# A change to a kernel

A Trainium2 kernel in Tile. Each change is traced through the code before it is run; then its result is given, and at the end why.

## The inputs

From the reference program:

~~~python
kernel_name = 'mk_gps_d1_gnn_r16_1fc262'
~~~

The reference program's inputs, by name, type and shape:

~~~text
x: float32 [3125, 256]
src: int32 [100000]
dst: int32 [100000]
L0_gnn_theta_w: float32 [256, 256]
L0_gnn_theta_b: float32 [256]
L0_gnn_phi_w: float32 [256, 256]
L0_gnn_phi_b: float32 [256]
L0_mix_w_qkv: float32 [1536, 256]
L0_mix_w_out: float32 [256, 512]
L0_mix_b_out: float32 [256]
L0_ffn_Wr: float32 [256, 8]
L0_ffn_br: float32 [8]
L0_ffn_ln_g: float32 [8, 256]
L0_ffn_ln_b: float32 [8, 256]
L0_ffn_W1: float32 [8, 256, 1024]
L0_ffn_b1: float32 [8, 1024]
L0_ffn_W2: float32 [8, 1024, 256]
L0_ffn_b2: float32 [8, 256]
~~~

## The kernel

This version passes the check below. Parts that the changes do not touch are left out, as marked.

~~~python
from contextlib import ExitStack
import concourse.bass as bass
import concourse.tile as tile
from concourse import mybir
from concourse._compat import with_exitstack
from concourse.masks import make_identity
F32 = mybir.dt.float32
BF16 = mybir.dt.bfloat16
I32 = mybir.dt.int32
I16 = mybir.dt.int16
U32 = mybir.dt.uint32
AF = mybir.ActivationFunctionType
OP = mybir.AluOpType
AX = mybir.AxisListType
PSUM = bass.MemoryType.PSUM
DRAM = bass.MemoryType.DRAM
P = 128
N = 3125
NT = 25
NP = NT * P
TAIL = N - (NT - 1) * P
D = 256
NE = 100000
T = 782
EP = P * T
HEADS, DH = 8, 64
INNER = HEADS * DH
E = 8
H = 1024
FC = H // P
SM = 4 + FC
EPS = 1e-5
NEG = -1.0e38
GROUPS = ((12, 25), (6, 12), (1, 6), (0, 1))
STEPS = (240, 161, 228, 153)
CAPS = (512, 256, 256)
G = len(GROUPS)
# ... lines 38 to 44 stand in the diff
@with_exitstack
def gps_layer(ctx: ExitStack, tc: tile.TileContext, x, src, dst, thetaT, phiT, gbias, wq, wkvT,
              woT, bout, wr, br, small, w1, w2, b2, out):
# ... lines 48 to 53 stand in the diff
    ahead = []
    def behind(now):
        for a in now:
            for b in ahead:
                tc.add_manual_dep(a.ins, b.ins.name, mybir.DependencyInfo(
                    mybir.DependencyClass.NoSync, mybir.DependencyReason.DATA), reason="issue order")
        ahead[:] = now
        issued.extend(now)
    def gather(to, table, index):
        got = nc.gpsimd.indirect_dma_start(out=to, out_offset=None, in_=table, in_offset=row_index(index))
        behind([got])
    def scatter(*rows):
        put = []
        for table, index, of in rows:
            put.append(nc.gpsimd.indirect_dma_start(out=table, out_offset=row_index(index), in_=of, in_offset=None))
            for b in put[:-1]:
                tc.declare_no_dep(put[-1].ins, b.ins, reason="distinct rows")
        behind(put)
    b_d = dram.tile([NP, D], F32, name="b_d")
    s_d = dram.tile([EP + 1, D], F32, name="s_d")
    c_d = dram.tile([NP + P, D], F32, name="c_d")
    xs_d = [dram.tile([E * cap + 2 * P * (GROUPS[g][1] - GROUPS[g][0]), D], F32, name=f"xs_d{g}")
            for g, cap in enumerate(CAPS)]
    ys_d = [dram.tile([E * cap + 1, D], F32, name=f"ys_d{g}") for g, cap in enumerate(CAPS)]
    ident = keep.tile([P, P], F32, name="ident")
    make_identity(nc, ident)
    win = ExitStack()
    wide = win.enter_context(tc.tile_pool(name="win", bufs=WN))
    mm = win.enter_context(tc.tile_pool(name="mm", bufs=2, space=PSUM))
    early = ExitStack()
    ea = early.enter_context(tc.tile_pool(name="early", bufs=1))
    apart = ea.tile([P, P], I32, name="apart")
    nc.gpsimd.iota(apart, pattern=[[1, P]], base=0, channel_multiplier=-1)
    before = keep.tile([P, P], F32, name="before")
    nc.vector.tensor_scalar(before, apart, 0.0, None, op0=OP.is_gt)
# ... lines 89 to 96 left out
    ones = keep.tile([P, P], F32, name="ones")
    nc.vector.memset(ones, 1.0)
# ... lines 99 to 112 left out
    x_sb = keep.tile([P, NT, D], F32, name="x_sb")
# ... lines 114 to 116 left out
    carry_i = keep.tile([P, G], I32, name="carry_i")
    through = keep.tile([P, G, P], F32, name="through")
    am_w = keep.tile([P, 2, 2 * D], F32, name="am_w")
    bias = keep.tile([1, 2 * D], F32, name="bias")
    wr_sb = keep.tile([P, 2, E], F32, name="wr_sb")
    br_sb = keep.tile([1, E], F32, name="br_sb")
    b2_sb = keep.tile([E, D], F32, name="b2_sb")
    sm = keep.tile([P, SM, E], F32, name="sm")
    bad = keep.tile([P, G], F32, name="bad")
# ... lines 126 to 128 left out
    full = keep.tile([P, E], F32, name="full")
# ... lines 130 to 133 left out
    def load_x():
        nc.vector.memset(x_sb[:, NT - 1, :], 0.0)
        for i0 in range(0, NT - 1, 6):
            nc.sync.dma_start(x_sb[:, i0:i0 + 6, :], x_rows[:, i0:i0 + 6, :])
        nc.sync.dma_start(x_sb[0:TAIL, NT - 1, :], x[(NT - 1) * P:N])
    def moments(pool, of, n):
        st = pool.tile([P, nc.vector.BN_STATS_DIM], F32, name=f"st{n}")
        nc.vector.bn_stats(st, of)
        mv = pool.tile([P, nc.vector.BN_AGGR_DIM], F32, name=f"mv{n}")
        nc.vector.bn_aggr(mv, st)
        return mv[:, 0:1], mv[:, 1:2]
    def normalize(to, of, mean, rs):
        nc.vector.tensor_scalar(to, of, mean, rs, op0=OP.subtract, op1=OP.mult)
    def norm_stages(work, ps, i, wb=None, b_rows=None, held=None):
        mean, var = moments(work, x_sb[:, i, :], 0)
        rs = work.tile([P, 1], F32, name="rs")
        nc.scalar.activation(rs, var, AF.Sqrt, bias=eps)
# ... lines 151 to 153 left out
        normalize(xn, x_sb[:, i, :], mean, rs)
        tr = ps.tile([P, 2, P], F32, name="tr")
        for c in range(2):
            nc.tensor.transpose(tr[:, c, :], xn[:, c * P:(c + 1) * P], ident)
        yield
        nc.scalar.copy(xnT[:, i], tr)
        yield
        if wb is not None:
            bp = ps.tile([P, D], F32, name="bp")
# ... lines 163 to 165 left out
            if i % 5 == 0:
                held["bt"] = work.tile([P, 5, D], F32, name="bt", bufs=2)
            nc.scalar.copy(held["bt"][:, i % 5, :], bp)
            if i % 5 == 4:
                nc.sync.dma_start(b_rows[:, i - 4:i + 1, :], held["bt"])
    def skewed(pieces, stages, also):
        pieces = list(pieces)
        for k in range(len(pieces) + max(ago for _, ago in stages)):
# ... lines 174 to 178 left out
    def search(pool, work, ps, flat):
        table = flat.rearrange("(r t) -> r t", t=KEYS)
        ends = work.tile([P, 2], I32, name="ends")
        with nc.allow_non_contiguous_dma(reason="one edge of each run"):
# ... lines 183 to 188 left out
        past_p = ps.tile([P, NT, 2], F32, name="past_p")
# ... lines 190 to 194 left out
        run = pool.tile([P, NT], F32, name="run")
        nc.vector.tensor_reduce(run, past_p, AX.X, OP.add)
        keys = {}
        def fetch():
            run_i = pool.tile([P, NT], I32, name="run_i")
            nc.vector.tensor_copy(run_i, run)
# ... lines 201 to 203 left out
        return run, keys, fetch
    def places(pool, ps, run, keys, bound):
        upto = pool.tile([P, NT + 1], F32, name="upto")
        nc.vector.memset(upto[:, NT:NT + 1], 0.0)
        for i in reversed(range(NT)):
            hit = pool.tile([P, KEYS], BF16, name="hit", bufs=2)
            nc.vector.tensor_scalar(hit, keys[i], node[:, i:i + 1], 0.0, op0=OP.is_ge, op1=OP.add,
                                    accum_out=upto[:, i:i + 1])
            yield 2
        nc.vector.scalar_tensor_tensor(upto[:, 0:NT], run, float(KEYS), upto[:, 0:NT], op0=OP.mult, op1=OP.add)
        next_p = ps.tile([P, NT], F32, name="mm")
# ... lines 215 to 219 left out
        nc.vector.tensor_tensor(has, has, upto[:, 0:NT], OP.mult)
        for (i0, i1), most in bound:
            nc.vector.tensor_scalar(end_i[:, i0:i1], has[:, i0:i1], float(most), None, op0=OP.min)
    def borders(pool, ps, firsts, lasts, ok):
# ... lines 224 to 230 left out
        next_p = ps.tile([P, n], F32, name="mm")
# ... lines 232 to 236 left out
        nc.vector.tensor_scalar(to, to, ok, None, op0=OP.mult)
        valid = pool.tile([P, n], F32, name="valid")
        nc.vector.tensor_scalar(valid, fl[:, 1, 0:n], 0.0, None, op0=OP.is_ge)
        nc.vector.tensor_tensor(to, to, valid, OP.mult)
        dump = pool.tile([P, 1], F32, name="dump")
        nc.vector.tensor_scalar(dump, lane, float(DUMP), None, op0=OP.add)
        nc.vector.tensor_scalar(valid, fl[:, 1, 0:n], dump, None, op0=OP.subtract)
        nc.vector.tensor_tensor(to, to, valid, OP.mult)
        nc.vector.tensor_scalar(carry_i[:, 0:n], to, dump, None, op0=OP.add)
        new = pool.tile([P, P], F32, name="new")
        rows = pool.tile([P, 2, P], F32, name="rows")
        for g in range(n):
            rows_p = ps.tile([P, 2, P], F32, name="mm")
            for k in range(2):
                nc.tensor.transpose(rows_p[:, k, :], fl[:, k, g:g + 1].to_broadcast([P, P]), ident)
            yield 2
            if g == 0:
                nc.vector.memset(new[:, 0:1], 1.0)
            else:
                nc.vector.tensor_tensor(new[:, 0:1], rows_p[:, 0, 0:1], rows[:, 1, P - 1:P], OP.not_equal)
            rows = pool.tile([P, 2, P], F32, name="rows")
            nc.vector.tensor_copy(rows, rows_p)
            nc.vector.tensor_tensor(new[:, 1:P], rows[:, 0, 1:P], rows[:, 1, 0:P - 1], OP.not_equal)
            nc.vector.tensor_tensor(through[:, g, :], rows[:, 0, :], rows[:, 1, :], OP.not_equal)
            nc.vector.tensor_tensor(through[:, g, :], through[:, g, :], new, OP.add)
            nc.vector.tensor_scalar(through[:, g, :], through[:, g, :], NEG, None, op0=OP.mult)
    def cuts(dstI, lo, hi):
        nc.vector.tensor_tensor(cut[:, lo + 1:hi], dstI[:, lo + 1:hi], dstI[:, lo:hi - 1], OP.not_equal)
        nc.vector.tensor_scalar(cut[:, lo + 1:hi], cut[:, lo + 1:hi], NEG, None, op0=OP.mult)
    def fold(g, j, t, last):
        if last is not None:
            nc.vector.scalar_tensor_tensor(g[:, j, :], last, cut[:, t:t + 1], g[:, j, :], op0=OP.add, op1=OP.max)
        return g[:, j, :]
    def carry(pool, ps, g, last, chain):
# ... lines 271 to 293 stand in the diff
        r1 = work.tile([P, D], F32, name="r1", bufs=4)
        gather(r1, table, end_i[:, i:i + 1])
        r2 = work.tile([P, D], F32, name="r2", bufs=4)
        nc.sync.dma_start(r2, c_d[i * P:(i + 1) * P, :])
        yield 2
        am = ps.tile([P, 2 * D], F32, name="am")
# ... lines 300 to 305 stand in the diff
        yield 5
        nc.vector.tensor_max(r1, r1, r2)
        nc.vector.tensor_add(r1, r1, give[:, 0:D])
        yield 1
        nc.vector.scalar_tensor_tensor(xi, r1, 0.0, xi, op0=OP.max, op1=OP.add)
        nc.vector.tensor_add(xi, xi, give[:, D:2 * D])
        yield 1
        mean, var = moments(work, xi, 1)
        rs = work.tile([P, 2], F32, name="rs1")
        nc.vector.tensor_scalar(rs[:, 0:1], var, EPS, None, op0=OP.add)
        nc.vector.reciprocal(rs[:, 1:2], rs[:, 0:1])
        nc.vector.tensor_scalar(rs[:, 1:2], rs[:, 1:2], var, EPS, op0=OP.mult, op1=OP.add)
        nc.scalar.activation(rs, rs, AF.Sqrt)
        yield 4
        nc.vector.reciprocal(rs, rs)
        xt = work.tile([P, D], F32, name="xt")
        normalize(xt, xi, mean, rs[:, 0:1])
        nc.scalar.activation(xn2[:, i, :], xt, AF.Copy, scale=rs[:, 1:2])
        yield 3
# ... lines 325 to 330 stand in the diff
        yield 2
        lg = ps.tile([P, E], F32, name="mm")
# ... lines 333 to 338 stand in the diff
        nc.vector.max(top, logit)
        nc.vector.max_index(top_i, top, logit)
    def shares(ro, i0, i1, top, top_i, made):
        nt = i1 - i0
        s0, s1 = share[:, 0, i0:i1], share[:, 1, i0:i1]
        nc.vector.tensor_sub(s1, top[:, :, 1], top[:, :, 0])
        nc.scalar.activation(s1, s1, AF.Exp)
        yield 4
        nc.vector.tensor_scalar(s0, s1, 1.0, None, op0=OP.add)
        nc.vector.reciprocal(s0, s0)
        nc.vector.tensor_mul(s1, s1, s0)
        which = ro.tile([P, nt, 2], F32, name="which")
        nc.vector.tensor_copy(which, top_i[:, :, 0:2])
        yield 1
        pick = ro.tile([P, 2, nt, E], F32, name="pick")
        for k in range(2):
            nc.vector.tensor_tensor(pick[:, k], which[:, :, k:k + 1].to_broadcast([P, nt, E]),
                                    count[:, None, :].to_broadcast([P, nt, E]), OP.is_equal)
        made.append(pick)
    def slots(ro, ps, g, pick):
        (i0, i1), cap = GROUPS[g], CAPS[g]
        nt = i1 - i0
        took = ro.tile([P, nt, E], F32, name="took")
        nc.vector.tensor_add(took, pick[:, 0], pick[:, 1])
        if i1 == NT:
            nc.vector.tensor_scalar(took[:, nt - 1, :], took[:, nt - 1, :], real, None, op0=OP.mult)
        cnt_p = ps.tile([P, 2, nt, E], F32, name="mm")
        nc.tensor.matmul(cnt_p[:, 0], before, took, start=True, stop=True)
        nc.tensor.matmul(cnt_p[:, 1], ones, took, start=True, stop=True)
# ... lines 368 to 371 left out
        for e in range(E):
            nc.vector.tensor_tensor_scan(upto[:, e, :], ones[:, 0:nt], tot[:, e, :], 0.0, op0=OP.mult, op1=OP.add)
            yield 0.25
        nc.vector.tensor_sub(upto, upto, tot)
        rank = ro.tile([P, nt, E], F32, name="rank")
        nc.vector.tensor_tensor(rank, cnt_p[:, 0], upto.rearrange("p e i -> p i e"), OP.add)
        over = ro.tile([P, nt, E], F32, name="over")
        nc.vector.tensor_scalar(over, rank, float(cap), None, op0=OP.is_ge)
        lost = ro.tile([P, nt, E], F32, name="lost")
        nc.vector.tensor_tensor(lost, over, took, OP.mult)
        nc.vector.tensor_reduce(bad[:, 1 + g:2 + g], lost.rearrange("p i e -> p (i e)"), AX.X, OP.add)
        yield 1
        base = ro.tile([P, E], F32, name="base")
        nc.vector.tensor_scalar(base, count, float(cap), None, op0=OP.mult)
        nc.vector.tensor_tensor(rank, rank, base[:, None, :].to_broadcast([P, nt, E]), OP.add)
        dump = ro.tile([P, nt], F32, name="dump2")
        nc.vector.tensor_scalar(dump, node[:, i0:i1], float(E * cap - i0 * P), None, op0=OP.add)
        away = ro.tile([P, nt, E], F32, name="away")
        nc.vector.tensor_tensor(away, dump[:, :, None].to_broadcast([P, nt, E]), rank, OP.subtract)
        nc.vector.tensor_tensor(away, away, over, OP.mult)
        nc.vector.tensor_tensor(rank, rank, away, OP.add)
        yield 1
        mine = ro.tile([P, 2, nt, E], F32, name="mine")
        nc.vector.tensor_tensor(mine, pick, rank[:, None, :, :].to_broadcast([P, 2, nt, E]), OP.mult)
        slot_f = ro.tile([P, 2, nt], F32, name="slot_f")
        nc.vector.tensor_reduce(slot_f, mine, AX.X, OP.add)
        nc.vector.tensor_scalar(from_i[:, :, i0:i1], slot_f, float(E * cap), None, op0=OP.min)
        out2 = ro.tile([P, nt], F32, name="out2")
        nc.vector.tensor_scalar(out2, slot_f[:, 1, :], float(E * cap), float(nt * P), op0=OP.is_ge, op1=OP.mult)
        nc.vector.tensor_tensor(slot_f[:, 1, :], slot_f[:, 1, :], out2, OP.add)
# ... lines 402 to 478 stand in the diff
        nc.vector.tensor_add(full, by[:, 0, :], by[:, 1, :])
        tr = mm.tile([P, 2, P], F32, name="mm")
# ... lines 481 to 515 stand in the diff
        for _ in steps:
            pass
    ET = mybir.EngineType
    by_hand = ExitStack()
    by_hand.enter_context(tc.manual_schedule(engines={ET.PE, ET.DVE, ET.Activation, ET.SP}))
    first = ExitStack()
    work = first.enter_context(tc.tile_pool(name="first", bufs=3))
    once = first.enter_context(tc.tile_pool(name="once", bufs=1))
    ps1 = first.enter_context(tc.tile_pool(name="first_p", bufs=2, space=PSUM))
    ps0 = first.enter_context(tc.tile_pool(name="past_p", bufs=1, space=PSUM))
    wb = once.tile([P, 2, D], F32, name="wb")
    nc.scalar.dma_start(am_w[:, :, 0:D], thetaT.rearrange("(c p) o -> p c o", p=P))
    nc.scalar.dma_start(wb, phiT.rearrange("(c p) o -> p c o", p=P))
    run, keys, run_keys = search(ea, once, ps0, dst)
    load_x()
    nc.vector.tensor_sub(wb, wb, am_w[:, :, 0:D])
    for g in range(G):
        nc.sync.dma_start(srcI[:, COL[g]:COL[g + 1]], rows_of(src, g))
        nc.sync.dma_start(dstI[:, COL[g]:COL[g + 1]], rows_of(dst, g))
    b_rows = b_d.rearrange("(i p) d -> p i d", p=P)
    b_held = {}
    skewed((norm_stages(work, ps1, i, wb, b_rows, b_held) for i in range(NT)), ((4, 5), (3, 4), (2, 3), (1, 2), (0, 0)), {8: run_keys})
    first.close()
    ea = early.enter_context(tc.tile_pool(name="early2", bufs=1))
    wkv = ea.tile([P, 2, 2 * INNER], F32, name="wkv")
    nc.scalar.dma_start(wkv, wkvT.rearrange("(c p) e -> p c e", p=P))
    mixp = early.enter_context(tc.tile_pool(name="mix", bufs=2))
    p1 = early.enter_context(tc.tile_pool(name="p1", bufs=1, space=PSUM))
    p2 = early.enter_context(tc.tile_pool(name="p2", bufs=2, space=PSUM))
# ... lines 545 to 549 left out
    def loads():
# ... lines 551 to 555 left out
        nc.scalar.dma_start(b2_sb, b2)
        nc.scalar.dma_start(sm, small)
# ... lines 558 to 562 left out
        nc.vector.tensor_add(bias[:, 0:D], am_b[:, D:2 * D], am_b[:, 2 * D:3 * D])
        nc.vector.tensor_copy(bias[:, D:2 * D], am_b[:, 0:D])
# ... lines 565 to 568 left out
        nc.scalar.dma_start(c_rows, low.to_broadcast([P, NT, D]))
        for g, cap in enumerate(CAPS):
            nc.scalar.dma_start(ys_d[g][E * cap:E * cap + 1, :], zero[0:1, 0, :])
            fill = xs_d[g][0:E * cap].rearrange("(e p t) d -> e p t d", p=P, e=E)
            for e in range(E):
                yield 6
                nc.scalar.dma_start(fill[e], zero.to_broadcast([P, cap // P, D]))
    def order():
        for g in range(1, G):
            cuts(dstI, COL[g], COL[g + 1])
            yield 1
        fl = ea.tile([P, 2, G + 1], F32, name="fl")
        for g in range(G):
# ... lines 582 to 585 left out
        prev_p = mm.tile([P, G], F32, name="mm")
        nc.tensor.matmul(prev_p, one_less, fl[:, 1, 1:G + 1], start=True, stop=False)
        nc.tensor.matmul(prev_p, wraps_b, fl[:, 1, 0:G], start=False, stop=True)
# ... lines 589 to 591 left out
        nc.vector.tensor_reduce(bad[:, 0:1], rises, AX.X, OP.add)
        yield 1
        flag = ea.tile([P, 2 * G], F32, name="flag")
        nc.vector.memset(flag[:, G:G + 1], 0.0)
        nc.vector.tensor_tensor(flag[:, 0:G], fl[:, 0, 0:G], prev_p, OP.is_gt)
        for g in range(1, G):
            nc.vector.tensor_scalar(flag[:, G + g:G + g + 1], fl[:, 0, g:g + 1], float(GROUPS[g - 1][0] * P), None,
                                    op0=OP.is_ge)
        rise = ea.tile([P, 1], F32, name="rise")
        nc.vector.tensor_reduce(rise, flag, AX.X, OP.add)
        nc.vector.tensor_add(bad[:, 0:1], bad[:, 0:1], rise)
        yield 1
        all_p = mm.tile([P, 1], F32, name="mm")
        nc.tensor.matmul(all_p, ones, bad[:, 0:1], start=True, stop=True)
# ... lines 606 to 608 left out
        firsts = [dstI[:, COL[g]:COL[g] + 1] for g in range(G)]
        lasts = [dstI[:, COL[g + 1] - 1:COL[g + 1]] for g in range(G)]
        yield from borders(ea, mm, firsts, lasts, ok)
        yield from places(ea, mm, run, keys, [(GROUPS[g], P * COL[g + 1]) for g in range(G)])
    dots_p = p1.tile([P, 4, P], F32, name="dots_p")
    def mixer_weights():
        wm = ea.tile([P, 2 * 2 * HEADS], F32, name="wm")
        wkv_h = wkv.rearrange("p c (h e) -> p (c h) e", e=DH)
        nc.vector.tensor_reduce(wm, wkv_h, AX.X, OP.add)
        nc.vector.tensor_scalar(wm, wm, 1.0 / DH, None, op0=OP.mult)
        nc.vector.tensor_tensor(wkv_h, wkv_h, wm[:, :, None].to_broadcast([P, 4 * HEADS, DH]), OP.subtract)
    def mixer(i):
# ... lines 621 to 629 left out
        nc.scalar.copy(vn, kv[:, 1, :])
        yield 3
        var = mixp.tile([P, 2 * HEADS], F32, name="var")
        nc.vector.tensor_reduce(var, sq, AX.X, OP.add)
        yield 2
        rs = mixp.tile([P, 2 * HEADS], F32, name="rsk")
        nc.scalar.activation(rs, var, AF.Sqrt, bias=eps, scale=1.0 / DH)
        yield 2
        nc.vector.reciprocal(rs, rs)
        both = mixp.tile([P, HEADS], F32, name="both")
        nc.vector.tensor_mul(both, rs[:, 0:HEADS], rs[:, HEADS:2 * HEADS])
        kn = mixp.tile([P, HEADS, DH], F32, name="kn")
        nc.vector.tensor_tensor(kn, kv[:, 0, :].rearrange("p (h e) -> p h e", e=DH),
                                both[:, :, None].to_broadcast([P, HEADS, DH]), OP.mult)
        yield 3
        knf = kn.rearrange("p h e -> p (h e)")
        for r in range(4):
            nc.tensor.matmul(dots_p[:, r, :], vn[:, r * P:(r + 1) * P], knf[:, r * P:(r + 1) * P],
                             start=(i == 0 and r == 0), stop=(i == NT - 1), skip_group_check=True)
    def mixer_product():
        yield 6
        dt = ea.tile([P, 4, P], F32, name="dt")
        nc.vector.memset(dt, 0.0)
        for s in range(2):
            half = slice(s * DH, (s + 1) * DH)
            nc.vector.tensor_scalar(dt[half, :, half], dots_p[half, :, half], 1.0 / N, None, op0=OP.mult)
        yield 1
        gs = ea.tile([P, 4, D], F32, name="gs")
        for r in range(4):
            gp = mm.tile([P, D], F32, name="mm")
            nc.tensor.matmul(gp, dt[:, r, :], wo_sb[:, r, :], start=True, stop=True)
            yield 2
            nc.scalar.copy(gs[:, r, :], gp)
        for c in range(2):
            mp = mm.tile([P, D], F32, name="mm")
            for r in range(4):
# ... lines 666 to 672 stand in the diff
        tasks.append([clock["now"] if at is None else at, clock["tasks"], task])
    def tick():
        while True:
            due = [t for t in tasks if t[0] <= clock["now"]]
            if not due:
                return
            one = min(due)
            before_it = len(issued)
            wait = next(one[2], None)
            if wait is None:
                tasks.remove(one)
            else:
                one[0] += wait
            clock["now"] += len(issued) - before_it
    late = ExitStack()
    at_hand = {}
    chain = []
    def open_late():
        early.close()
        for name, n in (("tok", 2), ("route", 1), ("wts", 2), ("act", 2), ("end", 4)):
# ... lines 693 to 700 stand in the diff
    both_ps = Both()
    def all_done(some):
        return not any(t[2] is one for t in tasks for one in some)
    def group(g):
        i0, i1 = GROUPS[g]
# ... lines 706 to 711 stand in the diff
        for i in range(i0, i1):
            one = token_tile(at_hand["tok"], both_ps, i, s_d[0:1 + P * COL[g + 1], :], top[:, i - i0, :],
                             top_i[:, i - i0, :])
            mine.append(one)
            start(one)
            yield PER_TILE
        while not all_done(mine):
            yield 1
        yield 1
        made = []
# ... lines 722 to 728 stand in the diff
        put = []
        for i in range(i0, i1):
            n = rows_in(i)
            for k in range(2):
                put.append((xs_d[g][:], slot_i[0:n, k, i:i + 1], xn2[0:n, i, :]))
        scatter(*put)
# ... lines 735 to 750 stand in the diff
        for k in range(2):
            gather(y[k][0:n], ys_d[g][:], from_i[0:n, k, i:i + 1])
        yield 6
        nc.vector.scalar_tensor_tensor(y[0][0:n], y[0][0:n], share[0:n, 0, i:i + 1], x_sb[0:n, i, :],
                                       op0=OP.mult, op1=OP.add)
        nc.vector.scalar_tensor_tensor(y[1][0:n], y[1][0:n], share[0:n, 1, i:i + 1], y[0][0:n],
                                       op0=OP.mult, op1=OP.add)
        nc.sync.dma_start(out[i * P:i * P + n, :], y[1][0:n])
    def starts(g):
        n = -(-STEPS[g] // W)
        at = [STEPS[g] * k // n for k in range(n + 1)]
        return [(a, b - a) for a, b in zip(at, at[1:])]
    def folding():
        for g in range(G):
            last = None
            rows = s_d[1 + P * COL[g]:1 + P * COL[g + 1], :].rearrange("(p t) d -> p t d", t=STEPS[g])
            for w, (t0, n) in enumerate(starts(g)):
                for j in range(n):
                    while clock["edges"] < COL[g] + t0 + j + LAG and clock["edges"] < T + LAG:
                        yield 1
                    last = fold(wins[g, w], j, COL[g] + t0 + j, last)
                nc.sync.dma_start(rows[:, t0:t0 + n, :], wins[g, w][:, 0:n, :])
            clock["last"] = last
            if g == 0:
                open_late()
            start(group(g))
    wins = {}
# ... lines 778 to 780 left out
    def mixers():
# ... lines 782 to 784 left out
        for i in range(NT):
            start(mixer(i))
            yield PER_MIX
        yield 12
        yield from mixer_product()
    start(mixers())
    for g in range(G):
        for w, (t0, n) in enumerate(starts(g)):
            wins[g, w] = wide.tile([P, W, D], F32, name="g")
            for j in range(n):
                t = COL[g] + t0 + j
                gather(wins[g, w][:, j, :], b_d[:], srcI[:, t:t + 1])
                clock["now"] += 1
                clock["edges"] += 1
                tick()
    while tasks:
        clock["now"] += 1
        clock["edges"] += 1
        tick()
    sum_p = mm.tile([1, G], F32, name="mm")
    nc.tensor.matmul(sum_p, ones[:, 0:1], bad, start=True, stop=True)
    odd_f = keep.tile([1, 1], F32, name="odd_f")
    nc.vector.tensor_reduce(odd_f, sum_p, AX.X, OP.add)
# ... lines 808 to 810 left out
    late.close()
# ... lines 812 to 814 left out
    with tc.If(wrong > 0), tc.tile_pool(name="general", bufs=1) as ge:
        flat_d = dram.tile([EP], I32, name="flat_d")
        dstI = ge.tile([P, T], I32, name="dstI")
        with tc.tile_pool(name="sort", bufs=1) as so, tc.tile_pool(name="sort_w", bufs=2) as sw, \
                tc.tile_pool(name="sort_p", bufs=1, space=PSUM) as ps:
# ... lines 820 to 823 left out
            nc.vector.tensor_scalar(rec[:, :, 0], raw, -1.0, float(N - 1), op0=OP.mult, op1=OP.add)
# ... lines 825 to 834 left out
            for step in range(2):
# ... lines 836 to 842 left out
                for v in range(kinds):
                    eq = sw.tile([P, T], F32, name="eq")
                    nc.vector.tensor_scalar(eq, key, float(v), None, op0=OP.is_equal)
                    nc.vector.tensor_reduce(num[:, v:v + 1], eq, AX.X, OP.add)
                pre_p = ps.tile([P, LOW], F32, name="pre_p")
                nc.tensor.matmul(pre_p[:, 0:kinds], before, num[:, 0:kinds], start=True, stop=True)
                tot_p = ps.tile([P, LOW], F32, name="tot_p")
                nc.tensor.matmul(tot_p[:, 0:kinds], ones, num[:, 0:kinds], start=True, stop=True)
# ... lines 851 to 853 left out
                nc.vector.tensor_tensor_scan(base[:, 0:kinds], ones[:, 0:kinds], tot[:, 0:kinds], 0.0,
                                             op0=OP.mult, op1=OP.add)
                nc.vector.tensor_sub(base[:, 0:kinds], base[:, 0:kinds], tot[:, 0:kinds])
                nc.vector.tensor_add(base[:, 0:kinds], base[:, 0:kinds], pre_p[:, 0:kinds])
                nc.vector.tensor_scalar(base[:, 0:kinds], base[:, 0:kinds], -1.0, None, op0=OP.add)
                nc.vector.memset(pos, 0.0)
                for v in range(kinds):
                    eq = sw.tile([P, T], F32, name="eq")
                    nc.vector.tensor_scalar(eq, key, float(v), None, op0=OP.is_equal)
                    run_ = sw.tile([P, T], F32, name="run")
                    nc.vector.tensor_tensor_scan(run_, all1, eq, base[:, v:v + 1], op0=OP.mult, op1=OP.add)
# ... lines 865 to 871 left out
            nc.vector.tensor_scalar(dstI, rec[:, :, 0], -1.0, float(N - 1), op0=OP.mult, op1=OP.add)
            nc.vector.tensor_copy(srcI, rec[:, :, 1])
            nc.sync.dma_start(flat_d.rearrange("(p t) -> p t", p=P), dstI)
        load_x()
        with tc.tile_pool(name="again", bufs=1) as ag, tc.tile_pool(name="again_w", bufs=2) as aw, \
                tc.tile_pool(name="again_mm", bufs=2, space=PSUM) as ps, \
                tc.tile_pool(name="again_p", bufs=1, space=PSUM) as ps1:
            run, keys, run_keys = search(ag, ag, ps1, flat_d)
            run_keys()
            all_of(places(ag, ps, run, keys, [((0, NT), EP)]))
            yes = ag.tile([P, 1], F32, name="yes")
            nc.vector.memset(yes, 1.0)
            all_of(borders(ag, ps, [dstI[:, 0:1]], [dstI[:, T - 1:T]], yes))
            cuts(dstI, 0, T)
            low = ag.tile([P, 1, D], F32, name="low")
            nc.vector.memset(low, NEG)
            nc.sync.dma_start(c_rows, low.to_broadcast([P, NT, D]))
            for i in range(NT):
                all_of(norm_stages(aw, ps1, i))
            rows = s_d[1:1 + EP, :].rearrange("(p t) d -> p t d", t=T)
            last = None
            for t0 in range(0, T, W):
                n = min(W, T - t0)
                g = aw.tile([P, W, D], F32, name="g")
                for j in range(n):
                    gather(g[:, j, :], b_d[:], srcI[:, t0 + j:t0 + j + 1])
                for j in range(n):
                    last = fold(g, j, t0 + j, last)
# ... lines 900 to 916 stand in the diff
    import numpy as np
    import concourse.bacc as bacc
    from concourse.bass_utils import run_bass_kernel_spmd
    a = np.asarray
    qkv = a(L0_mix_w_qkv)
    fill = np.zeros(EP - NE, np.int32)
    small = np.concatenate([a(L0_ffn_ln_g).reshape(E, 2, P), a(L0_ffn_ln_b).reshape(E, 2, P),
                            a(L0_ffn_b1).reshape(E, FC, P)], axis=1).transpose(2, 1, 0)
    arrays = {
        "x": a(x),
        "src": np.concatenate([a(src)[::-1], fill]),
        "dst": np.concatenate([a(dst)[::-1], np.full_like(fill, -1)]),
        "thetaT": a(L0_gnn_theta_w).T,
        "phiT": a(L0_gnn_phi_w).T,
        "gbias": np.concatenate([a(L0_gnn_theta_b), a(L0_gnn_phi_b)])[None],
        "wq": qkv[:INNER],
        "wkvT": qkv[INNER:].T,
        "woT": a(L0_mix_w_out).T,
        "bout": a(L0_mix_b_out)[None],
        "wr": a(L0_ffn_Wr),
        "br": a(L0_ffn_br)[None],
        "small": small,
        "w1": a(L0_ffn_W1).reshape(E, 2, P, FC, P).transpose(0, 2, 1, 3, 4),
        "w2": a(L0_ffn_W2).reshape(E, FC, P, D).transpose(0, 2, 1, 3),
        "b2": a(L0_ffn_b2),
    }
    arrays = {f"in_{k}": np.ascontiguousarray(v) for k, v in arrays.items()}
# ... lines 944 to 950 left out
~~~

## The check

Each version is built for the chip and then run in the instruction-level simulator with its race detector on. The run must end, and the outputs must be finite and agree with the reference within bounds. A version can fail by a data race, a semaphore race, a deadlock, NaN or inf, wrong values, a read of memory that it has not written, or a refusal by the build. The simulator fills memory that was never written with NaN and refuses most reads of bytes that still belong to an earlier tile. Tile gives a tile its slot at its first write; tiles of one tag take their slots in the order in which the code first writes them, while other ready work may be reordered; a deadlock over slots is found when the kernel is built.

## Change 1, to the kernel above

~~~diff
--- before.py
+++ after.py
@@ -38,7 +38,9 @@
 COL = [sum(STEPS[:g]) for g in range(G + 1)]
 W = 8
 WN = 4
-LAG, CARRIED, PER_TILE, PER_MIX, COST = 6, 4, 6, 8, 1.6
+LAG, CARRIED, PER_TILE, PER_MIX = 6, 4, 6, 8
+TICK = 1.25
+ROWS = 256
 KEYS = 391
 KR = EP // KEYS
 DUMP = NP
@@ -48,6 +50,9 @@
     nc = tc.nc
     keep = ctx.enter_context(tc.tile_pool(name="keep", bufs=1))
     dram = ctx.enter_context(tc.tile_pool(name="dram", bufs=1, space=DRAM))
+    clock = {"now": 0.0, "edges": 0, "tasks": 0, "pe": 0.0}
+    def on_pe(us):
+        clock["pe"] = max(clock["pe"], clock["now"]) + us / TICK
     def row_index(ap):
         return bass.IndirectOffsetOnAxis(ap=ap, axis=0)
     issued = []
@@ -271,23 +276,22 @@
         lt_p = ps.tile([P, 2, P], F32, name="mm")
         for c in range(2):
             nc.tensor.transpose(lt_p[:, c, :], last[:, c * P:(c + 1) * P], ident)
+        on_pe(0.7)
         yield 3
-        lt = pool.tile([P, 2, P], F32, name="lt", bufs=1)
-        nc.scalar.copy(lt, lt_p)
-        yield 2
         st = pool.tile([P, 2, P], F32, name="ct", bufs=2)
         for c in range(2):
-            nc.vector.tensor_tensor_scan(st[:, c, :], through[:, g, :], lt[:, c, :],
+            nc.vector.tensor_tensor_scan(st[:, c, :], through[:, g, :], lt_p[:, c, :],
                                          chain[0][:, c, P - 1:P] if chain else 0.0, op0=OP.add, op1=OP.max)
         chain[:] = [st]
         yield 2
         cr_p = ps.tile([P, D], F32, name="mm")
         for c in range(2):
             nc.tensor.transpose(cr_p[:, c * P:(c + 1) * P], st[:, c, :], ident)
+        on_pe(0.7)
         yield 3
         cr = pool.tile([P, D], F32, name="cr", bufs=1)
-        nc.scalar.copy(cr, cr_p)
-        yield 4
+        nc.vector.tensor_copy(cr, cr_p)
+        yield 3
         scatter((c_d[:], carry_i[:, g:g + 1], cr))
     def token_tile(work, ps, i, table, top, top_i):
         xi = x_sb[:, i, :]
@@ -300,6 +304,7 @@
         nc.tensor.matmul(am, ones[0:1, :], bias, start=True, stop=False)
         for c in range(2):
             nc.tensor.matmul(am, xnT[:, i, c, :], am_w[:, c, :], start=False, stop=(c == 1))
+        on_pe(2.6)
         yield 3
         give = work.tile([P, 2 * D], F32, name="give")
         nc.scalar.copy(give, am)
@@ -325,6 +330,7 @@
         tr = ps.tile([P, 2, P], F32, name="mm")
         for c in range(2):
             nc.tensor.transpose(tr[:, c, :], xt[:, c * P:(c + 1) * P], ident)
+        on_pe(0.6)
         yield 3
         xtT = work.tile([P, 2, P], F32, name="xtT")
         nc.scalar.copy(xtT, tr)
@@ -333,6 +339,7 @@
         nc.tensor.matmul(lg, ones[0:1, :], br_sb, start=True, stop=False)
         for c in range(2):
             nc.tensor.matmul(lg, xtT[:, c, :], wr_sb[:, c, :], start=False, stop=(c == 1))
+        on_pe(0.5)
         yield 6
         logit = work.tile([P, E], F32, name="logit")
         nc.vector.tensor_copy(logit, lg)
@@ -402,77 +409,122 @@
         nc.vector.tensor_copy(slot_i[:, :, i0:i1], slot_f)
     def rows_in(i):
         return P if i < NT - 1 else TAIL
-    def load_expert(wts, e):
-        w1t = wts.tile([P, 2, FC, P], F32, name="w1t")
-        nc.scalar.dma_start(w1t, w1[e])
-        w2t = wts.tile([P, FC, D], F32, name="w2t")
-        nc.scalar.dma_start(w2t, w2[e])
-        return w1t, w2t
-    def hidden(ps, hT, w1t, xe, e, n):
-        for f in range(FC):
-            hp = ps.tile([P, 512], F32, name="hp")
-            for c in range(2):
-                nc.tensor.matmul(hp[:, 0:n], w1t[:, c, f, :], xe[:, c, 0:n], start=(c == 0), stop=(c == 1))
-            nc.scalar.activation(hT[:, f, 0:n], hp[:, 0:n], AF.Gelu, bias=sm[:, 4 + f, e:e + 1])
-            yield f
-    def second(yp, hT, w2t, s, half, more=True):
-        for f in range(half * FC // 2, (half + 1) * FC // 2):
-            nc.tensor.matmul(yp, hT[:, f, s * P:(s + 1) * P], w2t[:, f, :], start=(f == 0),
-                             stop=(f == FC - 1 and not more))
-    def experts(wts, act, ps, hT, g):
+    def load_w1(pool, e, queue, name="w1t"):
+        w1t = pool.tile([P, 2, FC, P], F32, name=name)
+        queue.dma_start(w1t, w1[e])
+        return w1t
+    def load_w2(pool, e, queue, name="w2t"):
+        w2t = pool.tile([P, FC, D], F32, name=name)
+        queue.dma_start(w2t, w2[e])
+        return w2t
+    class Units:
+        def __init__(self, ps, act, n, whole=False):
+            self.ps, self.act, self.n, self.behind, self.whole = ps, act, n, None, whole
+        def run(self, e, w1t, xe, w2t, done, between):
+            n = self.n
+            hT = self.act.tile([P, FC, ROWS], F32, name="hT")
+            for f in range(FC):
+                hp = self.ps.tile([P, ROWS], F32, name="hp")
+                for c in range(2):
+                    nc.tensor.matmul(hp[:, 0:n], w1t[:, c, f, :], xe[:, c, 0:n], start=(c == 0), stop=(c == 1))
+                nc.scalar.activation(hT[:, f, 0:n], hp[:, 0:n], AF.Gelu, bias=sm[:, 4 + f, e:e + 1])
+                on_pe(n / P * 0.46)
+                self.second(f)
+                if f in between:
+                    between[f]()
+                yield
+            self.second(FC)
+            self.behind = [hT, w2t, done, {}]
+        def second(self, f):
+            if self.behind is None:
+                return
+            hT, w2t, done, yp = self.behind
+            ns = self.n // P
+            per = FC * ns // FC
+            if f and f * per % FC == 0:
+                done(f * per // FC - 1, yp[f * per // FC - 1])
+            if f == FC:
+                return
+            for k in range(f * per, (f + 1) * per):
+                r, q = k // FC, k % FC
+                if q == 0:
+                    yp[r] = self.ps.tile([P, D], F32, name="yp")
+                nc.tensor.matmul(yp[r], hT[:, q, r * P:(r + 1) * P], w2t[:, q, :], start=(q == 0),
+                                 stop=(q == FC - 1 and self.whole))
+            on_pe(per * 0.46)
+        def last(self):
+            for f in range(FC + 1):
+                self.second(f)
+                yield
+    def room(least=0.25):
+        return max(least, clock["pe"] - clock["now"])
+    def experts(wts, act, ps, g, after=None):
         cap = CAPS[g]
-        ns = cap // P
-        xs_rows = xs_d[g][0:E * cap].rearrange("(e p s) d -> e p s d", p=P, s=ns)
-        ys_rows = ys_d[g][0:E * cap].rearrange("(e p s) d -> e p s d", p=P, s=ns)
+        nh = cap // ROWS
+        ns = ROWS // P
+        xs_rows = xs_d[g][0:E * cap].rearrange("(e p h s) d -> e h p s d", p=P, h=nh, s=ns)
+        ys_rows = ys_d[g][0:E * cap].rearrange("(e p h s) d -> e h p s d", p=P, h=nh, s=ns)
         held = {}
-        def load(e):
-            held["w", e] = load_expert(wts, e)
-            held["b", e] = wts.tile([1, D], F32, name="b2r")
-            nc.scalar.dma_start(held["b", e], b2[e:e + 1, :])
-        def rows(e):
-            held["xs", e] = act.tile([P, 4, D], F32, name="xs")
-            nc.scalar.dma_start(held["xs", e][:, 0:ns, :], xs_rows[e])
-        def turn(e, c):
-            tr = ps.tile([P, 4, P], F32, name="trf", bufs=1)
-            for s in range(ns):
-                nc.tensor.transpose(tr[:, s, :], held["xs", e][:, s, c * P:(c + 1) * P], ident)
-            return tr
-        def scaled(e, c, tr):
-            if not c:
-                held["xe", e] = act.tile([P, 2, 512], F32, name="xe")
-            nc.scalar.activation(held["xe", e][:, c, 0:cap], tr[:, 0:ns, :].rearrange("p s k -> p (s k)"),
-                                 AF.Identity, bias=sm[:, 2 + c, e:e + 1], scale=sm[:, c, e:e + 1])
-        rows(0)
-        for e in range(2):
-            load(e)
-        yield 4
-        rows(1)
-        for c in range(2):
-            tr = turn(0, c)
-            yield COST
-            scaled(0, c, tr)
-        for e in range(E):
-            for f in hidden(ps, hT, held["w", e][0], held["xe", e], e, cap):
-                if f == 0 and 0 < e < E - 1:
-                    load(e + 1)
-                    rows(e + 1)
-                yield cap / 512 * COST
-            ys = act.tile([P, 4, D], F32, name="ys", bufs=1)
-            for s in range(ns):
-                yp = ps.tile([P, D], F32, name="yp")
-                second(yp, hT, held["w", e][1], s, 0)
-                yield COST
-                ahead_of = s < 2 and e + 1 < E
-                if ahead_of:
-                    tr = turn(e + 1, s)
-                second(yp, hT, held["w", e][1], s, 1)
-                nc.tensor.matmul(yp, ones[0:1, :], held["b", e], start=False, stop=True)
-                yield COST * (1.6 if ahead_of else 1.2)
-                if ahead_of:
-                    scaled(e + 1, s, tr)
-                nc.scalar.copy(ys[:, s, :], yp)
-            nc.scalar.dma_start(ys_rows[e], ys[:, 0:ns, :])
-    def dense_tile(wts, act, ps, mm, hT, i, pick):
+        lots = [(e, h) for e in range(E) for h in range(nh)]
+        def rows(u):
+            if u < len(lots):
+                held["xs", u] = act.tile([P, ns, D], F32, name="xs", bufs=4)
+                nc.scalar.dma_start(held["xs", u], xs_rows[lots[u]])
+        def turn(u):
+            if u < len(lots):
+                tr = ps.tile([P, 2, ROWS], F32, name="trf", bufs=1)
+                for c in range(2):
+                    for r in range(ns):
+                        nc.tensor.transpose(tr[:, c, r * P:(r + 1) * P], held["xs", u][:, r, c * P:(c + 1) * P], ident)
+                on_pe(ns * 0.6)
+                held["tr", u] = tr
+        def scaled(u):
+            if u < len(lots):
+                e = lots[u][0]
+                held["xe", u] = act.tile([P, 2, ROWS], F32, name="xe")
+                for c in range(2):
+                    nc.scalar.activation(held["xe", u][:, c, :], held["tr", u][:, c, :], AF.Identity,
+                                         bias=sm[:, 2 + c, e:e + 1], scale=sm[:, c, e:e + 1])
+        def next_w1(e):
+            if e < E:
+                held["w1", e] = load_w1(wts, e, nc.scalar)
+            elif after is not None:
+                after["w1", e - E] = load_w1(wts, e - E, nc.scalar)
+        def next_w2(e):
+            if e < E:
+                held["w2", e] = load_w2(wts, e, nc.scalar)
+            elif after is not None:
+                after["w2", e - E] = load_w2(wts, e - E, nc.scalar)
+        units = Units(ps, act, ROWS)
+        for u in range(3):
+            rows(u)
+            if u < 2:
+                next_w1(u)
+        next_w2(0)
+        yield 8
+        turn(0)
+        yield 2
+        scaled(0)
+        yield 2
+        for u, (e, h) in enumerate(lots):
+            ys = act.tile([P, ns, D], F32, name="ys")
+            def done(r, yp, e=e, h=h, ys=ys):
+                nc.tensor.matmul(yp, ident[0:E, e:e + 1].to_broadcast([E, P]), b2_sb, start=False, stop=True)
+                nc.scalar.copy(ys[:, r, :], yp)
+                if r == ns - 1:
+                    nc.scalar.dma_start(ys_rows[e, h], ys)
+            between = {1: lambda u=u: rows(u + 3), 4: lambda u=u: turn(u + 1), 6: lambda u=u: scaled(u + 1)}
+            if h == 0:
+                if e:
+                    between[0] = lambda e=e: next_w1(e + 1)
+                between[2] = lambda e=e: next_w2(e + 1)
+            for _ in units.run(e, held["w1", e], held["xe", u], held["w2", e], done, between):
+                yield room()
+        next_w1(E + 1)
+        for _ in units.last():
+            yield room()
+        next_w2(E + 1)
+    def dense_tile(act, ps, mm, i, pick, held, next_w1, next_w2, ahead_of):
         by = act.tile([P, 2, E], F32, name="by", bufs=1)
         for k in range(2):
             nc.vector.tensor_scalar(by[:, k, :], pick[:, k, 0, :], share[:, k, i:i + 1], None, op0=OP.mult)
@@ -481,35 +533,40 @@
         for c in range(2):
             nc.tensor.transpose(tr[:, c, :], xn2[:, i, c * P:(c + 1) * P], ident)
         xT = act.tile([P, 2, P], F32, name="xT", bufs=1)
-        nc.scalar.copy(xT, tr)
-        held = {}
+        nc.vector.tensor_copy(xT, tr)
+        yield 1
         def scaled(e):
-            held["xe", e] = act.tile([P, 2, 512], F32, name="xe")
-            for c in range(2):
-                nc.vector.tensor_scalar(held["xe", e][:, c, 0:P], xT[:, c, :], sm[:, c, e:e + 1],
-                                        sm[:, 2 + c, e:e + 1], op0=OP.mult, op1=OP.add)
-        for e in range(2):
-            held["w", e] = load_expert(wts, e)
+            if e < E:
+                held["xe", e] = act.tile([P, 2, ROWS], F32, name="xe")
+                for c in range(2):
+                    nc.vector.tensor_scalar(held["xe", e][:, c, 0:P], xT[:, c, :], sm[:, c, e:e + 1],
+                                            sm[:, 2 + c, e:e + 1], op0=OP.mult, op1=OP.add)
         scaled(0)
         o = act.tile([P, D], F32, name="o", bufs=1)
+        def second_bias():
+            bt_p = mm.tile([E, P], F32, name="mm")
+            nc.tensor.transpose(bt_p, full, ident)
+            bt = act.tile([E, P], F32, name="bt", bufs=1)
+            nc.vector.tensor_copy(bt, bt_p)
+            held["bt"] = bt
+        def add_bias():
+            bb = mm.tile([P, D], F32, name="mm")
+            nc.tensor.matmul(bb, held["bt"], b2_sb, start=True, stop=True)
+            nc.vector.tensor_add(o, x_sb[:, i, :], bb)
+        units = Units(ps, act, P, True)
         for e in range(E):
-            for f in hidden(ps, hT, held["w", e][0], held["xe", e], e, P):
-                if f == 0 and 0 < e < E - 1:
-                    held["w", e + 1] = load_expert(wts, e + 1)
-            if e + 1 < E:
-                scaled(e + 1)
+            def done(r, yp, e=e):
+                nc.vector.scalar_tensor_tensor(o, yp, full[:, e:e + 1], o, op0=OP.mult, op1=OP.add)
+            between = {1: lambda e=e: scaled(e + 1)}
             if e == 0:
-                bt_p = mm.tile([E, P], F32, name="mm")
-                nc.tensor.transpose(bt_p, full, ident)
-                bt = act.tile([E, P], F32, name="bt", bufs=1)
-                nc.scalar.copy(bt, bt_p)
-                bb = mm.tile([P, D], F32, name="mm")
-                nc.tensor.matmul(bb, bt, b2_sb, start=True, stop=True)
-                nc.vector.tensor_add(o, x_sb[:, i, :], bb)
-            yp = ps.tile([P, D], F32, name="yp")
-            second(yp, hT, held["w", e][1], 0, 0)
-            second(yp, hT, held["w", e][1], 0, 1, False)
-            nc.vector.scalar_tensor_tensor(o, yp, full[:, e:e + 1], o, op0=OP.mult, op1=OP.add)
+                between.update({2: second_bias, 4: add_bias})
+            if e:
+                between[0] = lambda e=e: next_w1(e - 1 + ahead_of)
+                between[7] = lambda e=e: next_w2(e - 1 + ahead_of)
+            for _ in units.run(e, held["w1", e], held["xe", e], held["w2", e], done, between):
+                yield 1
+        for _ in units.last():
+            yield 1
         n = rows_in(i)
         nc.sync.dma_start(out[i * P:i * P + n, :], o[0:n])
     def all_of(steps):
@@ -666,7 +723,6 @@
                 nc.tensor.matmul(mp, wq_sb[:, r, c * P:(c + 1) * P], gs[:, r, :], start=(r == 0), stop=(r == 3))
             yield 3
             nc.scalar.copy(am_w[:, c, D:2 * D], mp)
-    clock = {"now": 0.0, "edges": 0, "tasks": 0}
     tasks = []
     def start(task, at=None):
         clock["tasks"] += 1
@@ -693,8 +749,7 @@
             at_hand[name] = late.enter_context(tc.tile_pool(name=name, bufs=n))
         at_hand["ffp"] = late.enter_context(tc.tile_pool(name="ffp", bufs=2, space=PSUM))
         at_hand["amp"] = late.enter_context(tc.tile_pool(name="amp", bufs=1, space=PSUM))
-        hold = late.enter_context(tc.tile_pool(name="hold", bufs=1))
-        at_hand["hT"] = hold.tile([P, FC, 512], F32, name="hT")
+        at_hand["dense"] = {}
     class Both:
         def tile(self, shape, dt, name):
             return (at_hand["amp"] if name == "am" else mm).tile(shape, dt, name=name)
@@ -706,6 +761,10 @@
         ro = at_hand["route"]
         top = ro.tile([P, i1 - i0, E], F32, name="top")
         top_i = ro.tile([P, i1 - i0, E], U32, name="top_i")
+        if g == G - 1:
+            for e in (2, 3):
+                dense_w1(e)
+                dense_w2(e)
         yield from carry(at_hand["tok"], mm, g, clock["last"], chain)
         yield CARRIED
         mine = []
@@ -722,7 +781,7 @@
         yield from shares(ro, i0, i1, top, top_i, made)
         yield 1
         if g == G - 1:
-            dense_tile(at_hand["wts"], at_hand["act"], at_hand["ffp"], mm, at_hand["hT"], 0, made[0])
+            yield from dense_tile(at_hand["act"], at_hand["ffp"], mm, 0, made[0], at_hand["dense"], dense_w1, dense_w2, 4)
             return
         yield from slots(ro, mm, g, made[0])
         yield 6
@@ -735,16 +794,24 @@
         yield 1
         while clock.get("ffn") is not None and not all_done([clock["ffn"]]):
             yield 1
-        clock["ffn"] = experts(at_hand["wts"], at_hand["act"], at_hand["ffp"], at_hand["hT"], g)
+        clock["ffn"] = experts(at_hand["wts"], at_hand["act"], at_hand["ffp"], g, at_hand["dense"] if g == G - 2 else None)
         start(clock["ffn"])
         yield 1
         ffn = clock["ffn"]
         while not all_done([ffn]):
             yield 1
-        yield 16
+        yield 24
         for i in range(i0, i1):
             start(combine(g, i))
             yield 4
+    def dense_w1(e):
+        if e < E:
+            at_hand["dense"]["w1", e] = (load_w1(wide, e, nc.sync, "g") if e // 2 % 2 else
+                                         load_w1(at_hand["wts"], e, nc.sync))
+    def dense_w2(e):
+        if e < E:
+            at_hand["dense"]["w2", e] = (load_w2(wide, e, nc.sync, "g") if e // 2 % 2 else
+                                         load_w2(at_hand["wts"], e, nc.sync))
     def combine(g, i):
         n = rows_in(i)
         y = [at_hand["end"].tile([P, D], F32, name=f"y{k}") for k in range(2)]
@@ -900,17 +967,25 @@
                 nc.sync.dma_start(rows[:, t0:t0 + n, :], g[:, 0:n, :])
             all_of(carry(ag, ps, 0, last, []))
         with tc.tile_pool(name="all", bufs=2) as al, tc.tile_pool(name="all_w", bufs=2) as aw, \
-                tc.tile_pool(name="all_1", bufs=1) as a1, \
                 tc.tile_pool(name="all_p", bufs=2, space=PSUM) as ps, \
                 tc.tile_pool(name="all_mm", bufs=1, space=PSUM) as pm:
-            hT = a1.tile([P, FC, 512], F32, name="hT")
             for i in range(NT):
                 top = al.tile([P, 1, E], F32, name="top")
                 top_i = al.tile([P, 1, E], U32, name="top_i")
                 all_of(token_tile(al, pm, i, s_d[:], top[:, 0, :], top_i[:, 0, :]))
                 made = []
                 all_of(shares(al, i, i + 1, top, top_i, made))
-                dense_tile(aw, al, ps, pm, hT, i, made[0])
+                held = {}
+                def next_w1(e):
+                    if e < E:
+                        held["w1", e] = load_w1(aw, e, nc.sync)
+                def next_w2(e):
+                    if e < E:
+                        held["w2", e] = load_w2(aw, e, nc.sync)
+                for e in range(2):
+                    next_w1(e)
+                    next_w2(e)
+                all_of(dense_tile(al, ps, pm, i, made[0], held, next_w1, next_w2, 2))
 def kernel(x, src, dst, L0_gnn_theta_w, L0_gnn_theta_b, L0_gnn_phi_w, L0_gnn_phi_b, L0_mix_w_qkv,
            L0_mix_w_out, L0_mix_b_out, L0_ffn_Wr, L0_ffn_br, L0_ffn_ln_g, L0_ffn_ln_b, L0_ffn_W1,
            L0_ffn_b1, L0_ffn_W2, L0_ffn_b2):
~~~

### Trace

1. Hunks, in order.
   - Constants: COST goes; TICK and ROWS=256 arrive.
   - `clock` moves up, `on_pe` is added.
   - `carry`: `lt` is dropped, the scan reads `lt_p` in PSUM, `cr` is copied by VectorE.
   - `token_tile`: three `on_pe` calls.
   - Experts: `load_expert` splits into `load_w1`/`load_w2` (tags `w1t`, `w2t`); `Units` delays the second product by one unit; `hT` becomes a tile of pool `act`; `hp` is [P,256]; `trf` is [P,2,256]; `xs` has 4 bufs; the bias comes by a matmul with `b2_sb`.
   - `dense_tile` becomes a generator; its weights come from `wts` and, for e=2,3,6,7, from `wide` tag `g`.
   - `open_late`: pool `hold` goes, dict `dense` comes.
   - `group`, `combine` timing, and the general path's weights and call.

2. `carry`. `nc.vector.tensor_tensor_scan(st[:, c, :], through[:, g, :], lt_p[:, c, :], ...)`: are the operands legal? `through` is in SBUF and `lt_p` in PSUM, so one tensor input is from PSUM, which the Trainium skill's PSUM page permits. The chained initial value is SBUF. `lt_p` is written by the two transposes just before. `cr` is read from `cr_p` by VectorE, also legal. This closes.

3. PSUM banks in the late phase: `mm` 2, `amp` 1, `ffp` with hp 2, yp 2, trf 1. The total is 8 banks. `trf` is 2*256*4 = 2048 bytes, exactly one bank; `hp` is 1 KiB. Each fits.

4. Loop arithmetic in `Units.second`. For ROWS=256, ns=2 and per = 8*2//8 = 2. f=0 gives k=0,1 (r=0, q=0,1); f=3 gives k=6,7 (r=0, q=6,7). At f=4, 4*2%8=0, so done(0, yp[0]), then k=8,9 opens yp[1]. At f=7, k=14,15. At f=8, done(1, yp[1]) and return. Every q appears once per r. For the dense tile n=128, per=1, and done(0) falls at f=8 alone, with stop at q=7 since `whole` is true. The indices hold.

5. Bias matmul: `ident[0:E, e:e+1].to_broadcast([E, P])` is K=8, M=128, and `b2_sb` is [8,256]. The column of the identity picks row e. It closes the group with start=False, stop=True in the same bank. The values are right.

6. Row views: "(e p h s) d -> e h p s d" is used for both `xs_d` and `ys_d`, with p outer, h then s. A slot read at (e,h,p,s) is written back at the same (e,h,p,s), so the slot numbering of `slots` is kept.

7. Weight life. The pool line is `("wts", 2)`, and `load_w2` gives no bufs, so tag `w2t` has two slots. Which tiles of `w2t` are live when each load is written? For g=0, CAPS is 512, nh=2, and lots are (0,0),(0,1),(1,0),(1,1),...
   - Prologue: `next_w2(0)` fills slot A.
   - Unit (0,0), f=2: `next_w2(1)` fills slot B. Behind is None.
   - Unit (0,1): no weight loads, since h is 1. Behind is (0,0) with w2(0). At the end `self.behind = [hT, w2t, done, {}]` holds w2(0) again, for (0,1).
   - Unit (1,0): f=0 runs `next_w1(2)`. w1(0) had its last reader at f=7 of (0,1), so that slot is free once those matmuls finish. At f=2, after `self.second(2)`, `between[2]` runs `next_w2(2)`, the third tile of `w2t`.

8. At that moment, does w2(0) still have readers to come? The behind unit is (0,1), and `second(3)` to `second(7)` of this same run still read `w2t[:, q, :]` of w2(0), with k=6 to 15. These matmuls are traced after the DMA. So slot A is released only after the matmul with k=15, in `second(7)` of unit (1,0).

9. Can the DMA wait for that release harmlessly? It is `queue.dma_start(w2t, w2[e])` with queue `nc.scalar`, and `tc.manual_schedule(engines={ET.PE, ET.DVE, ET.Activation, ET.SP})` keeps the Activation stream in written order. The Trainium skill's DMA page says a semaphore wait happens on the issuing sequencer before dispatch, so the Activation stream stands at this DMA. Behind it in order come the Gelu activations of f=3, 4 and on.

10. Does TensorE reach `second(7)` without them? `hp` has two buffers in `ffp`. The matmul for hp at f=3 takes the buffer of f=1, whose Gelu stands before the DMA; f=4 takes that of f=2, whose Gelu also stands before the DMA. hp at f=5 needs the buffer of f=3, whose Gelu stands after the DMA. PE is also in written order, so hp(5) precedes `second(5)`, `second(6)` and `second(7)`. `done(0)` at f=4 copies on Activation, also after the DMA.
    The ring is: DMA w2(2) → release of w2(0) → matmuls of `second(7)` → hp(5) → Gelu(3) → DMA w2(2). Nothing breaks it.

11. Could the third tile be given another slot? Slot B holds w2(1), whose readers come later still, in unit (1,1) and after. Neither slot can be free. Task interleaving through `yield room()` does not alter the order inside the experts generator. The same ring forms for g=1,2 with nh=1: in unit (1,0), behind is (0,0) with w2(0), and the load is again at f=2.

12. Contrast with the dense tile: `between[7]` runs `next_w2(e - 1 + ahead_of)` after `second(7)`, so all readers of w2(e-1) are already written. With e=1, the tile e=4 goes to `wts`, whose two slots hold 0 and 1, and w2(0) is finished. No ring there. w1(4) at f=0 of e=1 likewise follows the last reader of w1(0). For e=2 and 3, `wide` tag `g` tiles are 8*256*4 = 8192 bytes, and `w1t` is 2*8*128*4 = 8192 bytes, so the sizes agree.

13. Other places. `rows(u+3)` with `xs` bufs=4 reuses the buffer of u-1, whose `turn` ran in unit u-2. `hT` with 2 buffers: in unit u the tile replaces that of u-2, whose second product ended in unit u-1. `trf` with one buffer: `scaled` at f=6 follows `turn` at f=4, before the next turn. `scaled(u+1)` takes `xe` of u-1, done. `ys` with 2 buffers: the tile of unit u first gets its write in unit u+1, after that of u-1. These close. In the general path, `next_w2(e+1)` for e≥1 lands at f=7, also after the last reader.

14. Weighing: the printed lines carry one fault, which needs no particular timing. The third `w2t` load of the first expert pass stands on the in-order Activation stream ahead of the Gelus its own slot release depends on. A wait cycle over slots of this kind should be found while the kernel is built, before any value is computed. The forecast is a deadlock.

Verdict before the run: it deadlocks (chance of passing: 6 in 100).

### Result

The version deadlocked.

~~~text
DeadlockException: Deadlock detected!
Tile w2t_4194 (needed by I-4195, InstDMACopy from kernel.py::418) is waiting for a slot of tag 'w2t' (without tag= or offset=, a tile's tag is its name) of pool 'wts' (bufs=2); all of that tag's slots are held by w2t_3878, w2t_3963.
Tile hp_4251 (needed by I-4252, InstMatmult from kernel.py::429) is waiting for a slot of tag 'hp' (without tag= or offset=, a tile's tag is its name) of pool 'ffp' (bufs=2); all of that tag's slots are held by hp_4207, hp_4222.
Tile r1_4558 (needed by I-4561, InstDMACopy from kernel.py::68) is waiting for a slot of tag 'r1' (without tag= or offset=, a tile's tag is its name) of pool 'tok' (bufs=4); all of that tag's slots are held by r1_4288, r1_4348, r1_4414, r1_4479.
If the tiles on a line above must be live at the same time, raise bufs= for their tag or give some of them another tag.
  line 1023, in kernel: with tile.TileContext(nc) as tc:
~~~

## Trying a fix

Steps 7 to 10 found this fault: w2t_4194 is the third tile of tag w2t in pool wts, w2t_3878 and w2t_3963 hold both slots, and hp_4251 stands in the ring. The load can be written after second(7), when the slot's last readers are written.

~~~diff
--- before.py
+++ after.py
@@ -518,5 +518,5 @@
                 if e:
                     between[0] = lambda e=e: next_w1(e + 1)
-                between[2] = lambda e=e: next_w2(e + 1)
+                between[7] = lambda e=e: next_w2(e + 1)
             for _ in units.run(e, held["w1", e], held["xe", u], held["w2", e], done, between):
                 yield room()
~~~

At f=7 of unit (e,0) every matmul on w2(e-1) is already written, and those matmuls need only Gelus written before the DMA. w2(e+1) is first read one unit after (e+1,0), so the load is still early enough, also for the first dense weights. No yield, tile size or slot count changes. The remaining risk is a second ring where the dense tile meets the end of the last expert pass, or a race that the deadlock hid. That risk looks smaller than the gain. Chance of passing: 83 in 100.

The patched version passed the check.

The pass confirms that the load at `between[7]` removes the ring; the patched version was not run on a chip. The patch cures the fault for the check. It keeps the delayed product and gives up only part of the load's lead: the load now stands after that unit's eight Gelus. The dense tile and the general path already load `w2t` at f=7, so no other printed place needs mending.

## Why change 1 failed

The deciding rule is that an in-order queue must not hold a load ahead of work that the release of the load's slot needs. It comes from the code and the message. Before the change no product was delayed: `load(e + 1)` stood at f=0 of an expert, after the previous expert's last reader of `w2t`.

On a chip. The build stops while the instructions are being ordered, so no program exists and nothing reaches a chip.

The trace in hindsight. The forecast was right, by the real cause. Steps 7 to 10 decided it, and the ring they give holds. The ids fit: the two `hp` tiles that hold the slots are numbered between I-4195 and `hp_4251`, as the Gelus of f=3 and 4 behind the load require. Step 11's claim for g=1 and 2 follows from nh=1, but no run tested it alone. Step 12's contrast with `between[7]` of the dense tile matches the repair. The pass of the patched version agrees with the closings in steps 2 to 6, though it tests none of them alone.

To carry over. When a software-pipelined product is delayed, list which readers of the oldest weight tile are still unwritten where the next load of that tag is issued. If no slot of the tag can be free without those readers, and the load stands in an in-order queue ahead of work that they need, directly or through other slots and queues, the build finds a cycle.
